# A change to a kernel

A Trainium2 kernel in raw Bass. Each change is traced through the code before it is run; then its result is given, and at the end why.

## The inputs

From the reference program:

~~~python
kernel_name = 'mk_flamingo_gated_d1_seqx_r8_4bc8f0'
~~~

The reference program's inputs, by name, type and shape:

~~~text
x: float32 [32, 64, 512]
ctx_4096: float32 [32, 64, 512]
g_xattn: float32 [1]
g_ffn: float32 [1]
L0_xattn_Wq: float32 [512, 64]
L0_xattn_Wk: float32 [512, 64]
L0_xattn_Wv: float32 [512, 64]
L0_xattn_Wo: float32 [64, 512]
L0_xattn_bo: float32 [64]
L0_xattn_g: float32 [1, 64, 1]
L0_ffn_gate_qweight: int32 [64, 1376]
L0_ffn_gate_scales: float16 [4, 1376]
L0_ffn_gate_zeros: int32 [4, 172]
L0_ffn_up_qweight: int32 [64, 1376]
L0_ffn_up_scales: float16 [4, 1376]
L0_ffn_up_zeros: int32 [4, 172]
L0_ffn_down_qweight: int32 [172, 512]
L0_ffn_down_scales: float16 [11, 512]
L0_ffn_down_zeros: int32 [11, 64]
~~~

## The kernel

This version passes the check below. Parts that the changes do not touch are left out, as marked.

~~~python
from contextlib import ExitStack
import concourse.bass as bass
from concourse import mybir
F32, F32R, BF16, F16, I32 = (mybir.dt.float32, mybir.dt.float32r, mybir.dt.bfloat16, mybir.dt.float16,
                             mybir.dt.int32)
ALU = mybir.AluOpType
ACT = mybir.ActivationFunctionType
AX = mybir.AxisListType
P = 128
BATCH, C, N = 32, 64, 512
HEADS, DH = 8, 64
O = HEADS * DH
OT = O // P
NT = N // P
PAIRS = BATCH // 2
EPS = 1e-5
INTER, GROUP, PACK = 1376, 128, 8
GH = N // GROUP
IT = (INTER + P - 1) // P
ROWS = BATCH * C
CHUNK = 512
CHUNKS = ROWS // CHUNK
TPC = CHUNK // P
XSCALE = 256.0
POOL_CONSTS = 25
DVE_CONSTS = 6
DOWNS = 4
assert IT == DOWNS * (PAIRS // 2 - 2 - GH) + 3
ZW = 16
ZROWS = GH * INTER // PACK // ZW
ZWD = 22
ZROWSD = IT * N // PACK // ZWD
def width(it):
    return min(P, INTER - it * P)
def at_least(p, n):
    return not isinstance(p, int) or p >= n
def moments(pool, stats, work, inv_counts, half_eps, minus_half, step, before):
    count = [0]
    def tt(out, a, b, op):
        ins = pool.tensor_tensor(out, a, b, op)
        count[0] += 1
        if count[0] <= 7:
            ins.then_inc(step, 1)
            pool.wait_ge(step, before + count[0])
        return ins
# ... lines 46 to 53 left out
def attention(nc, x, ctx, g_xattn, wq, wk, wv, wo, bo, g, matrices, xall, stats2, ident, w_gu, d_int,
              ek, ekT, xT_hi, xT_lo, scale_T):
    with ExitStack() as st:
        def sb(name, shape, dt=F32):
            return st.enter_context(nc.sbuf_tensor(name, shape, dt))
        def sem(name):
            return st.enter_context(nc.semaphore(name))
# ... lines 61 to 64 left out
        head_of_row = staging[:, 4 * O:5 * O].rearrange("r (t o) -> r t o", o=P)
        wqT_hi, wqT_lo = sb("wqT_hi", [P, O], F32R), sb("wqT_lo", [P, O], F32R)
        wkT_hi, wkT_lo = sb("wkT_hi", [P, O], F32R), sb("wkT_lo", [P, O], F32R)
        woT = sb("woT", [P, OT, C])
        foldT = sb("foldT", [P, 2, HEADS, C])
        spread = sb("spread", [P, OT, P], F32R)
        minus_spread = sb("minus_spread", [P, OT, P], F32R)
        head_sum = sb("head_sum", [P, 2, 32])
        batch_sum = sb("batch_sum", [P, 32])
# ... lines 74 to 90 left out
        den = sb("den", [P, N])
        den_sq = sb("den_sq", [P, C])
        rden = sb("rden", [P, C])
        rden_parts = sb("rden_parts", [P, 2, C], F32R)
        rden_rows = sb("rden_rows", [P, N], F32R)
        kctxT = sb("kctxT", [P, O])
        fold = sb("fold", [P, 2 * OT, C])
        y0 = sb("y0", [P, N])
# ... lines 99 to 115 left out
        zeros_plus = [nc.dram_tensor(f"zeros_plus{m}", shape, BF16, kind="Internal").ap()
# ... lines 117 to 121 left out
        dve_pair, k_pair, act_pair = (st.enter_context(nc.psum_tensor(f"pair{i}", [P, 2, 512], F32)) for i in range(3))
        small = [st.enter_context(nc.psum_tensor(f"small{i}", [P, 512], F32)) for i in range(2)]
# ... lines 124 to 128 left out
        pool_consts, dve_consts = sem("pool_consts"), sem("dve_consts")
        weights_T, wT_ready, fold_mm, fold_ready = (sem(n) for n in ("weights_T", "wT_ready", "fold_mm", "fold_ready"))
        gate_parts = sem("gate_parts")
        wT_hi_ready, wT_lo_ready = sem("wT_hi_ready"), sem("wT_lo_ready")
        rden_step, norm_step, ss_bounded, bn2_done, yn_ready, rn_mm = (
            sem(n) for n in ("rden_step", "norm_step", "ss_bounded", "bn2_done", "yn_ready", "rn_mm"))
        loaded = [sem("loaded_even"), sem("loaded_odd")]
        ln_stats, pool_step, rstd_ready, xn_ready = (
            sem(n) for n in ("ln_stats", "pool_step", "rstd_ready", "xn_ready"))
        x_hi, x_lo, c_hi, c_lo = (sem(n) for n in ("x_hi", "x_lo", "c_hi", "c_lo"))
        t_mm, k_mm, q_mm, kt_mm, b_mm = (sem(n) for n in ("t_mm", "k_mm", "q_mm", "kt_mm", "b_mm"))
        t_max, k_max, k_exp, kt_evac, q_exp, q_norm = (
            sem(n) for n in ("t_max", "k_max", "k_exp", "kt_evac", "q_exp", "q_norm"))
        d_mm, a_mm, m_mm, qmaxT_mm, ct_mm, f_mm, ss_mm = (
            sem(n) for n in ("d_mm", "a_mm", "m_mm", "qmaxT_mm", "ct_mm", "f_mm", "ss_mm"))
        d_evac, a_evac, m_evac, qmaxT_evac, ct_evac, y_evac, ss_evac = (
            sem(n) for n in ("d_evac", "a_evac", "m_evac", "qmaxT_evac", "ct_evac", "y_evac", "ss_evac"))
        kinv_ready, rden_ready, rn_ready, x1_done = (
            sem(n) for n in ("kinv_ready", "rden_ready", "rn_ready", "x1_done"))
        den_spread, rden_gathered, ss_spread, rn_gathered = (
            sem(n) for n in ("den_spread", "rden_gathered", "ss_spread", "rn_gathered"))
        scales_in, s_cast, sT_mm, sT_ready = sem("scales_in"), sem("s_cast"), sem("sT_mm"), sem("sT_ready")
        ln2_step, xn2_ready, xT_mm, xT_hi_ready, xT_lo_ready = (
            sem(n) for n in ("ln2_step", "xn2_ready", "xT_mm", "xT_hi_ready", "xT_lo_ready"))
# ... lines 153 to 156 left out
        ln2_parts = [(0, PAIRS - 4), (PAIRS - 4, 2), (PAIRS - 2, 1), (PAIRS - 1, 1)]
        def unpacked_in(p, kind):
            if kind < 2:
                return 16 * (p - 1)
            return 16 * (2 * GH + 2 * (p - 1 - 2 * GH) - (1 if isinstance(p, int) and p == PAIRS - 1 else 0))
        block = st.enter_context(nc.Block())
        x_rows = x.rearrange("(p two) c n -> p (two c) n", two=2)
        ctx_rows = ctx.rearrange("(p two) c n -> p (two c) n", two=2)
        def half(b):
            return slice(b * C, (b + 1) * C)
        def masks_made(eng):
            eng.wait_ge(pool_consts, POOL_CONSTS)
            eng.wait_ge(dve_consts, DVE_CONSTS)
        def load_weight_twice(eng, w, dst, done):
            for twice in range(2):
                eng.dma_start(dst[:, :, twice, :], w.rearrange("(t p) c -> p t c", p=P)).then_inc(done, 16)
        @block.sync
        def _(sp):
            def load(p, par):
                sp.dma_start(xall[:, p, :], x_rows[p]).then_inc(loaded[par], 16)
                sp.dma_start(ctx_raw[:, par, :], ctx_rows[p]).then_inc(loaded[par], 16)
            def row(ap):
                return ap.rearrange("(c one) -> c one", one=1)
            load(0, 0)
# ... lines 181 to 198 left out
            sp.dma_start(zeros_plus[2].rearrange("g n -> (g n)").rearrange("(r n) -> r n", n=ZWD * PACK),
                         zero_plus[2 * ZROWS:2 * ZROWS + ZROWSD, :]).then_inc(zplus_out, 16)
            def load_weights(p, kind, k, count):
                qweight = matrices[kind][0]
                cols = qweight.shape[1]
# ... lines 204 to 211 left out
                for c in range(count):
                    words = qweight[bass.ds((k + c) * (GROUP // PACK), rows // PACK), :]
                    sp.dma_start(packed[0:rows, c * cols:(c + 1) * cols],
                                 words.unsqueeze(1).to_broadcast([rows // PACK, PACK, cols])).then_inc(packed_in, 16)
            def step(p, par, project, combine, residual, following=None, more=True):
                if combine:
                    r = p - 1
                    sp.wait_ge(d_evac, r + 1)
                    for grp in range(4):
                        sp.dma_start(den_sq[32 * grp:32 * grp + 32, :],
                                     den[32 * grp:32 * grp + 4, :].rearrange("h (k m) -> h k m", m=C)
                                     ).then_inc(den_spread, 16)
                    sp.wait_ge(rden_ready, r + 1)
                    for b in range(2):
                        for part in range(2):
                            rows = b * C + part * HEADS
                            sp.dma_start(rden_rows[rows:rows + HEADS, :].bitcast(F32).rearrange("r (k m) -> r k m", m=C),
                                         rden_parts[half(b), part, :].bitcast(F32)).then_inc(rden_gathered, 16)
                if residual:
                    r2 = p - 2
                    sp.wait_ge(ss_evac, r2 + 1)
                    for b in range(2):
                        sp.dma_start(ss_sq[half(b), :],
                                     ss_rows[b::32, :].rearrange("q (k m) -> q k m", m=8)).then_inc(ss_spread, 16)
                if residual:
                    sp.wait_ge(rn_ready, 2 * r2 + 2)
                    for part in range(2):
                        sp.dma_start(rn_rows[2 * part:2 * part + 2, :].bitcast(F32).rearrange("b (k m) -> b k m", m=8),
                                     rn_parts[:, part, :].bitcast(F32)).then_inc(rn_gathered, 16)
                if project and more:
                    sp.wait_ge(ct_mm, p + 1)
                    load(p + 2, par)
                if following:
                    load_weights(p + 1, *following)
# ... lines 246 to 265 left out
        def _(pool):
            made = [0]
            def then(ins):
                made[0] += 1
                ins.then_inc(pool_consts, 1)
                pool.wait_ge(pool_consts, made[0])
            def layernorm(p):
                pool.wait_ge(ln_stats, p + 1)
                moments(pool, stats[:, :], ln_work[:, :], inv_counts[:, :], half_eps[:, :], minus_half[:, 0:1], pool_step,
                        7 * p).then_inc(rstd_ready, 1)
                pool.wait_ge(rstd_ready, p + 1)
            def inverse_norm(r):
                pool.wait_ge(ss_bounded, r + 1)
                pool.tensor_tensor(rn_sq[:, :], ss_max[:, :], minus_half[:, :], ALU.pow).then_inc(norm_step, 1)
                pool.wait_ge(norm_step, r + 1)
                pool.tensor_tensor(rn_parts[:, 0, :], rn_sq[:, :], ones[:, :], ALU.mult).then_inc(rn_ready, 1)
                pool.wait_ge(rn_ready, 2 * r + 1)
                pool.tensor_tensor(rn_parts[:, 1, :], rn_sq[:, :], rn_parts[:, 0, :].bitcast(F32),
                                   ALU.subtract).then_inc(rn_ready, 1)
                pool.wait_ge(rn_ready, 2 * r + 2)
            def ctx_low(p, par):
                pool.wait_ge(c_hi, p + 1)
                pool.tensor_tensor(cs_lo[:, par, :], ctx_raw[:, par, :], cs_hi[:, par, :].bitcast(F32),
                                   ALU.subtract).then_inc(c_lo, 1)
            def x_low(p, par):
                pool.wait_ge(x_hi, p + 1)
                pool.tensor_tensor(xs_lo[:, par, :], xn[:, :], xs_hi[:, par, :].bitcast(F32),
                                   ALU.subtract).then_inc(x_lo, 1)
            def step(p, par, residual, following=True):
                if following:
                    ctx_low(p + 1, 1 - par)
                    layernorm(p + 1)
                    x_low(p + 1, 1 - par)
                if residual:
                    inverse_norm(p - 2)
# ... lines 301 to 326 left out
            then(pool.memset(batch_sum[:, :], 0.0))
            for e in range(2):
                for tt in range(2):
                    then(pool.memset(head_sum[half(e), tt, :].rearrange("o (m f) -> o m f", f=4)[:, :, 2 * tt + e],
                                     float(DH) ** 0.5))
                then(pool.memset(batch_sum[half(e), :].rearrange("o (m f) -> o m f", f=2)[:, :, e], 1.0))
            assert made[0] == POOL_CONSTS, made[0]
# ... lines 334 to 338 left out
            step(PAIRS - 2, 0, True)
            def second_moments(part):
                first, count = ln2_parts[part]
                before, work = 9 * part, ln2_work[:, first:first + count, :]
                pool.wait_ge(bn2_done, first + count)
                moments(pool, stats2[:, first:first + count, :], work, inv_counts[:, :].unsqueeze(1).to_broadcast([P, count, 2]),
                        half_eps[:, :].unsqueeze(1).to_broadcast([P, count, 2]),
                        minus_half[:, 0:1].unsqueeze(1).to_broadcast([P, count, 1]), ln2_step, before).then_inc(ln2_step, 1)
                pool.wait_ge(ln2_step, before + 8)
                pool.tensor_scalar(work[..., 6:7], work[..., 7:8], XSCALE, None, ALU.mult).then_inc(ln2_step, 1)
                pool.wait_ge(ln2_step, before + 9)
            second_moments(0)
# ... lines 351 to 356 left out
        def k_slot(b, t):
            return b * OT + t
        @block.scalar
        def _(act):
# ... lines 361 to 363 left out
            def ctx_high(p, i, par):
                act.wait_ge(loaded[par], 32 * (i + 1))
                act.activation(cs_hi[:, par, :], ctx_raw[:, par, :], ACT.Copy).then_inc(c_hi, 1)
            def x_high(p, par):
                act.wait_ge(xn_ready, p + 1)
                act.activation(xs_hi[:, par, :], xn[:, :], ACT.Copy).then_inc(x_hi, 1)
            ctx_high(0, 0, 0)
            act.wait_ge(weights_T, 1)
            act.activation(wqT_hi[:, :], wq_ps, ACT.Copy).then_inc(wT_hi_ready, 1)
            act.wait_ge(weights_T, 2)
            act.activation(wkT_hi[:, :], wk_ps, ACT.Copy, scale=-1.0).then_inc(wT_hi_ready, 1)
            x_high(0, 0)
            act.wait_ge(weights_T, 3)
            act.activation(woT[:, :, :].rearrange("p t c -> p (t c)"), wo_ps[:, 0:OT * C], ACT.Copy).then_inc(wT_ready, 1)
            act.wait_ge(fold_mm, 1)
            act.wait_ge(dve_consts, DVE_CONSTS)
            for b in range(2):
                for e in range(2):
                    act.activation(foldT[half(b), b, e::2, :], f_ps[e][half(b), :].rearrange("c (h d) -> c h d", d=C)[:, e::2, :],
                                   ACT.Copy).then_inc(fold_ready, 1)
            act.wait_ge(pool_consts, POOL_CONSTS)
            act.activation(spread[:, :, :], head_of_row[:, :, :], ACT.Copy).then_inc(wT_ready, 1)
            act.activation(minus_spread[:, :, :], head_of_row[:, :, :], ACT.Copy, scale=-1.0).then_inc(wT_ready, 1)
            act.activation(spread_batch[:, :], batch_of_row[:, :], ACT.Copy).then_inc(wT_ready, 1)
            act.wait_ge(small_in, 16 * 5)
            act.activation(tanh_col[:, :], tanh_col[:, :], ACT.Tanh).then_inc(gate_parts, 1)
            def step(p, i, par, project, combine, residual, last=False, drain=False):
                r = p - 1
                first = isinstance(p, int) and p == 0
                def k_exp_tile(t, b):
                    act.wait_ge(k_max, 4 * p + t + 1)
                    if t == 0 and b == 0 and not first:
                        act.wait_ge(kt_mm, 4 * p)
                        act.wait_ge(kinv_ready, p)
                    act.activation(ek[:, b, t, :], k_pairs[t % 2][:, b, :], ACT.Exp, bias=kneg[:, b, t:t + 1],
                                   scale=-1.0, accum_out=ksum[:, k_slot(b, t):k_slot(b, t) + 1]).then_inc(k_exp, 1)
                def k_transposed(t):
                    act.wait_ge(kt_mm, 4 * p + t + 1)
                    act.activation(ekT[:, t, :, :], act_pair[:, :, :], ACT.Copy).then_inc(kt_evac, 1)
                def q_exp_tile(t):
                    act.wait_ge(q_mm, 4 * p + t + 1)
                    act.activation(eq[:, par, t, :, :], k_pair[:, :, :], ACT.Exp).then_inc(q_exp, 1)
                def denominators():
                    act.wait_ge(d_mm, r + 1)
                    act.activation(den[:, :], small[0][:, :], ACT.Copy).then_inc(d_evac, 1)
                def outputs():
                    act.wait_ge(f_mm, r)
                    act.activation(y0[:, :], small[1][:, :], ACT.Identity, bias=bo_col[:, 0:1]).then_inc(y_evac, 1)
                    act.activation(ysq[:, :], small[1][:, :], ACT.Square, bias=bo_col[:, 0:1]).then_inc(y_evac, 1)
                def context():
                    act.wait_ge(a_mm, r + 1)
                    act.activation(kctxT[:, :], small[0][:, :], ACT.Copy).then_inc(a_evac, 1)
                def squared_norms():
                    act.wait_ge(ss_mm, r)
                    act.activation(ss_rows[:, :], small[1][:, 0:P], ACT.Copy).then_inc(ss_evac, 1)
# ... lines 419 to 471 left out
            def transposed(first, end):
                for k in range(first, end):
                    act.wait_ge(xT_mm, k + 1)
                    act.activation(xT_hi[:, :, k * P:(k + 1) * P], drain_ring[k % 4].rearrange("k (g r) -> k g r", g=GH),
                                   ACT.Copy).then_inc(xT_hi_ready, 1)
# ... lines 477 to 488 left out
        def _(pe):
# ... lines 490 to 501 left out
            last.then_inc(weights_T, 1)
            pe.wait_ge(wT_ready, 1)
            for h in range(HEADS):
                rows = half(h % 2)
# ... lines 506 to 509 left out
            def step(p, i, par, project, combine, residual, drain=False):
                r = p - 1
                qpar = 1 - par
                def t_logits(t):
                    if not project:
                        return
                    if t == 0:
                        pe.wait_ge(x_hi, p + 1)
                        if residual:
                            pe.wait_ge(q_norm, 4 * r)
                        elif combine:
                            pe.wait_ge(t_max, 4 * p)
                    else:
                        pe.wait_ge(t_max, 4 * p + t)
                    for b in range(2):
                        last = pe.matmul(dve_pair[:, b, :], xs_hi[half(b), par, t * P:(t + 1) * P], wqT_hi[half(b), :],
                                         start=True, stop=True)
                    last.then_inc(t_mm, 1)
                def k_logits(t):
                    if not project:
# ... lines 530 to 542 left out
                    for n, (w, c) in enumerate(((wkT_hi, cs_hi), (wkT_lo, cs_hi), (wkT_hi, cs_lo))):
                        for b in range(2):
                            last = pe.matmul(out[:, b, :], w[half(b), cols], c[half(b), par, :], start=(n == 0), stop=(n == 2))
                    last.then_inc(k_mm, 1)
                def output(t):
                    if not residual:
                        return
                    if t == 0:
                        pe.wait_ge(q_norm, 4 * r)
                        pe.wait_ge(m_evac, r)
                        if at_least(p, 3):
                            pe.wait_ge(yn_ready, r - 1)
                        if not drain or combine:
                            pe.wait_ge(ct_evac, r + 1)
# ... lines 557 to 563 left out
                def denominators():
                    if not combine:
                        return
                    pe.wait_ge(q_exp, 4 * r + 4)
                    if at_least(p, 3):
                        pe.wait_ge(yn_ready, r - 1)
                    if isinstance(p, int) and p == 1:
                        pe.wait_ge(pool_consts, POOL_CONSTS)
                    for tt in range(2):
                        for grp in range(4):
# ... lines 574 to 577 left out
                def context(t):
                    if not combine:
                        return
                    if t == 0:
                        pe.wait_ge(kt_evac, 4 * r + 4)
                        pe.wait_ge(ct_evac, r + 1)
                        pe.wait_ge(d_evac, r + 1)
                    for b in range(2):
                        last = pe.matmul(small[0][half(b), :], ctxT[:, t, half(b)], ekT[:, t, b, :],
                                         start=(t == 0), stop=(t == NT - 1))
                    if t == NT - 1:
                        last.then_inc(a_mm, 1)
                def squared_norms():
                    if not residual:
                        return
                    pe.wait_ge(y_evac, 2 * r)
                    for q in range(4):
                        last = pe.matmul(small[1][32 * q:32 * q + 32, 0:P], batch_sum[:, :], ysq[:, q * P:(q + 1) * P],
                                         start=True, stop=True)
                    last.then_inc(ss_mm, 1)
                def q_max_rows():
                    if not project:
                        return
                    pe.wait_ge(t_max, 4 * p + 4)
                    if residual:
                        pe.wait_ge(ss_evac, r)
                    elif combine:
                        pe.wait_ge(ct_evac, r + 1)
                    for t in range(NT):
                        last = pe.transpose(small[1][:, t * P:(t + 1) * P],
                                            qmax[:, t, :, :].rearrange("n b h -> n (b h)"), ident[:, :])
                    last.then_inc(qmaxT_mm, 1)
                def fold_context():
                    if not combine:
                        return
                    pe.wait_ge(a_evac, r + 1)
                    for b in range(2):
                        for t in range(OT):
                            for e in range(2):
                                last = pe.matmul(small[0][half(e), k_slot(b, t) * C:(k_slot(b, t) + 1) * C],
                                                 kctxT[:, t * P + e * DH:t * P + (e + 1) * DH],
                                                 foldT[:, b, 2 * t + e, :], start=True, stop=True)
                    last.then_inc(m_mm, 1)
                def spread_reciprocals(t):
                    if not combine:
                        return
                    if t == 0:
                        pe.wait_ge(rden_gathered, 64 * (r + 1))
                        if project:
                            pe.wait_ge(t_max, 4 * p + 4)
                        else:
                            pe.wait_ge(q_norm, 4 * r)
                    else:
                        pe.wait_ge(q_norm, 4 * r + t)
                    for b in range(2):
                        last = pe.matmul(dve_pair[:, b, :], spread[half(b), t, :], rden_rows[half(b), :],
                                         start=True, stop=True)
                    last.then_inc(b_mm, 1)
                def q_logits(t):
                    if not project:
                        return
                    if t == 0:
                        pe.wait_ge(k_exp, 8 * p + 6)
                        pe.wait_ge(x_lo, p + 1)
                        pe.wait_ge(qmaxT_evac, p + 1)
                        if not combine:
                            pe.wait_ge(wT_ready, 4)
                    else:
                        pe.wait_ge(q_exp, 4 * p + t)
                    cols = slice(t * P, (t + 1) * P)
                    for n, (w, v) in enumerate(((wqT_hi, xs_hi), (wqT_lo, xs_hi), (wqT_hi, xs_lo))):
                        for b in range(2):
                            pe.matmul(k_pair[:, b, :], w[half(b), cols], v[half(b), par, :], start=(n == 0), stop=False)
                    for b in range(2):
                        last = pe.matmul(k_pair[:, b, :], minus_spread[half(b), t, :], qmax_rows[half(b), :],
                                         start=False, stop=True)
                    last.then_inc(q_mm, 1)
                def k_transposed(t):
                    if not project:
                        return
                    if t == 0:
                        pe.wait_ge(k_exp, 8 * p + 8)
                    else:
                        pe.wait_ge(kt_evac, 4 * p + t)
                    for b in range(2):
                        for ot in range(OT):
                            last = pe.transpose(act_pair[:, b, ot * P:(ot + 1) * P], ek[:, b, ot, t * P:(t + 1) * P],
                                                ident[:, :])
                    last.then_inc(kt_mm, 1)
                def ctx_transposed():
                    if not project:
                        return
                    pe.wait_ge(loaded[par], 32 * (i + 1))
                    pe.wait_ge(qmaxT_evac, p + 1)
                    for t in range(NT):
                        last = pe.transpose(small[1][:, t * P:(t + 1) * P], ctx_raw[:, par, t * P:(t + 1) * P], ident[:, :])
                    last.then_inc(ct_mm, 1)
                def spread_inverse_norm():
                    if not residual:
                        return
                    pe.wait_ge(rn_gathered, 32 * r)
                    if combine:
                        pe.wait_ge(m_evac, r + 1)
                    else:
                        pe.wait_ge(yn_ready, r - 1)
                    pe.matmul(small[0][:, :], spread_batch[:, :], rn_rows[:, :], start=True, stop=True).then_inc(rn_mm, 1)
                def ffn_input(*tiles):
                    for k in tiles:
                        if k == 3:
                            pe.wait_ge(s_cast, 1)
                            for it in range(IT):
                                w = width(it)
                                last = pe.transpose(drain_ring[3][0:w, it * 8:(it + 1) * 8], s_rows[:, it * P:it * P + w],
                                                    ident[0:8, 0:8])
                            last.then_inc(sT_mm, 1)
                            pe.wait_ge(sT_ready, 2)
                        if k >= 4:
                            pe.wait_ge(xT_lo_ready, k - 3)
                        pe.wait_ge(xn2_ready, k + 1)
                        for g in range(GH):
                            last = pe.transpose(drain_ring[k % 4][:, g * P:(g + 1) * P], xn2[:, k % 2, g * P:(g + 1) * P],
                                                ident[:, :])
                        last.then_inc(xT_mm, 1)
                if drain:
# ... lines 702 to 705 left out
                    if combine:
# ... lines 707 to 714 left out
                        squared_norms()
                        ffn_input(6, 7)
                        fold_context()
                        spread_reciprocals(0)
                        spread_reciprocals(1)
                        ffn_input(8)
                        spread_reciprocals(2)
                        ffn_input(9)
                        spread_reciprocals(3)
                        ffn_input(10, 11)
                        spread_inverse_norm()
                    else:
# ... lines 727 to 749 left out
                context(3)
                q_max_rows()
                fold_context()
                spread_reciprocals(0)
                q_logits(0)
                k_transposed(0)
                ctx_transposed()
                spread_reciprocals(1)
                q_logits(1)
                k_transposed(1)
                spread_reciprocals(2)
                q_logits(2)
                k_transposed(2)
                spread_inverse_norm()
                spread_reciprocals(3)
                q_logits(3)
                k_transposed(3)
            step(0, 0, 0, True, False, False)
# ... lines 768 to 778 left out
        def _(dve):
            def layernorm_stats(p, i, par):
                dve.wait_ge(loaded[par], 32 * (i + 1))
                if not (isinstance(p, int) and p == 0):
                    dve.wait_ge(rstd_ready, p)
                dve.bn_stats(stats[:, :], xall[:, p, :]).then_inc(ln_stats, 1)
            def layernorm_apply(p):
                dve.wait_ge(rstd_ready, p + 1)
                if not (isinstance(p, int) and p == 0):
                    dve.wait_ge(x_lo, p)
                dve.tensor_scalar(xn[:, :], xall[:, p, :], ln_work[:, 0:1], ln_work[:, 7:8], ALU.subtract,
                                  ALU.mult).then_inc(xn_ready, 1)
            dve.memset(zero_words[:, :], 0).then_inc(dve_consts, 1)
            dve.memset(qmax[:, :, :, :], 0.0).then_inc(dve_consts, 1)
            layernorm_stats(0, 0, 0)
            dve.memset(foldT[:, :, :, :], 0.0).then_inc(dve_consts, 1)
            dve.memset(rden_rows[:, :].bitcast(F32), 0.0).then_inc(dve_consts, 1)
            dve.memset(rn_rows[:, :].bitcast(F32), 0.0).then_inc(dve_consts, 1)
            dve.memset(ss_sq[:, :], 0.0).then_inc(dve_consts, 1)
            layernorm_apply(0)
            for n, (ps, hi, lo, sign) in enumerate(((wq_ps, wqT_hi, wqT_lo, 1.0), (wk_ps, wkT_hi, wkT_lo, -1.0))):
                dve.wait_ge(wT_hi_ready, n + 1)
                dve.scalar_tensor_tensor(out=lo[:, :], in0=ps, scalar=sign, in1=hi[:, :].bitcast(F32), op0=ALU.mult,
                                         op1=ALU.subtract).then_inc(wT_lo_ready, 1)
            dve.wait_ge(zwords_in, 48)
            for e in range(PACK):
# ... lines 805 to 810 left out
            def gates():
                dve.wait_ge(gate_parts, 1)
                dve.tensor_scalar(gate_col[:, :], g_col[:, :], tanh_col[:, 0:1], float(C) ** 0.5, ALU.mult,
                                  ALU.mult).then_inc(gate_parts, 1)
                dve.wait_ge(gate_parts, 2)
                masks_made(dve)
                dve.tensor_scalar(nibble[:, :], lane[:, :], 31, None, ALU.bitwise_and).then_inc(nib, 1)
            def weight_rows(kind, k):
                return width(k) if kind == 2 and isinstance(k, int) else P
            def nibbles(p, kind, k, count):
                word = packed[0:weight_rows(kind, k), 0:count * matrices[kind][0].shape[1]]
                dve.wait_ge(packed_in, unpacked_in(p, kind))
                dve.tensor_scalar(word, word, nibble[0:weight_rows(kind, k), 0:1], 15, ALU.logical_shift_right,
                                  ALU.bitwise_and).then_inc(nib, 1)
            def less_zero(p, kind, k, count, part):
                rows, cols = weight_rows(kind, k), matrices[kind][0].shape[1]
                if kind == 2:
# ... lines 828 to 842 left out
            def step(p, i, par, project, combine, residual, last=False, weights=None, drain=False):
                r, r2 = p - 1, p - 2
                def maxima(t):
                    dve.wait_ge(t_mm, 4 * p + t + 1)
                    dve.tensor_reduce(qmax[:, t, :, 0:HEADS], dve_pair[:, :, :].rearrange("n b (h d) -> n b h d", d=DH),
                                      AX.X, ALU.max).then_inc(t_max, 1)
                    dve.wait_ge(k_mm, 4 * p + t + 1)
                    dve.tensor_reduce(kneg[:, :, t], k_pairs[t % 2][:, :, :], AX.X, ALU.min).then_inc(k_max, 1)
                def normalise(t):
                    dve.wait_ge(b_mm, 4 * r + t + 1)
                    e = eq[:, 1 - par, t, :, :]
                    dve.tensor_tensor(e, e, dve_pair[:, :, :], ALU.mult).then_inc(q_norm, 1)
                def reciprocals():
                    dve.wait_ge(den_spread, 64 * (r + 1))
                    dve.reciprocal(rden[:, :], den_sq[:, :]).then_inc(rden_step, 1)
                    dve.wait_ge(rden_step, 2 * r + 1)
                    if residual:
                        dve.wait_ge(rden_gathered, 64 * r)
                    dve.tensor_copy(rden_parts[:, 0, :], rden[:, :]).then_inc(rden_step, 1)
                    dve.wait_ge(rden_step, 2 * r + 2)
                    dve.tensor_tensor(rden_parts[:, 1, :], rden[:, :], rden_parts[:, 0, :].bitcast(F32),
                                      ALU.subtract).then_inc(rden_ready, 1)
                if project:
                    maxima(0)
                    if not last:
# ... lines 868 to 887 left out
                if residual:
                    dve.wait_ge(ss_spread, 32 * (r2 + 1))
                    dve.tensor_scalar(ss_max[:, :], ss_sq[:, :], 1e-24, None, ALU.max).then_inc(ss_bounded, 1)
                if combine:
                    dve.wait_ge(m_mm, r + 1)
# ... lines 893 to 921 left out
            def ffn_low(k):
                cols = slice(k * P, (k + 1) * P)
                dve.wait_ge(a_mm, PAIRS)
                dve.wait_ge(xT_hi_ready, k + 1)
                dve.tensor_tensor(xT_lo[:, :, cols], drain_ring[k % 4].rearrange("k (g r) -> k g r", g=GH),
                                  xT_hi[:, :, cols], ALU.subtract).then_inc(xT_lo_ready, 1)
            def ffn_input(first, end):
                for k in range(first, end):
                    part = [n for n, (start, _) in enumerate(ln2_parts) if k >= start][-1]
                    dve.wait_ge(ln2_step, 9 * part + 9)
                    if k == 0:
                        dve.wait_ge(ct_mm, PAIRS)
                    if k >= 2:
                        dve.wait_ge(xT_mm, k - 1)
                    dve.tensor_scalar(xn2[:, k % 2, :], xall[:, k, :], ln2_work[:, k, 0:1], ln2_work[:, k, 6:7],
                                      ALU.subtract, ALU.mult).then_inc(xn2_ready, 1)
                    if k >= 2:
                        ffn_low(k - 2)
# ... lines 940 to 958 left out
def feed_forward(nc, xall, w_gu, d_int, xT_hi, xT_lo, scale_T, g_ffn, down_scales, out):
    with ExitStack() as st:
        def sb(name, shape, dt=F32):
            return st.enter_context(nc.sbuf_tensor(name, shape, dt))
        def sem(name):
            return st.enter_context(nc.semaphore(name))
# ... lines 965 to 973 left out
        bank = [st.enter_context(nc.psum_tensor(f"ffn_bank{i}", [P, 512], F32)) for i in range(8)]
# ... lines 975 to 983 left out
        def last_unit(j, it, first):
            if it:
                return j, it - 1, first
            return None if first else (j - 1, IT - 1, isinstance(j, int) and j == 1)
        def two_units_back(j, it, first):
            return last_unit(*last_unit(j, it, first))
        def projected(j, it, first=None):
            return (IT - 1 + TPC) * j + (it + 1 if it < IT - 1 else it + TPC)
        @block.sync
        def _(sp):
            sp.dma_start(tanh_col[:, :], g_ffn.rearrange("(c one) -> c one", one=1).to_broadcast([P, 1])).then_inc(small_in, 16)
            sp.dma_start(d_scale[:, :, :].rearrange("p g n -> p (g n)"),
                         down_scales.rearrange("g n -> (g n)").partition_broadcast(P)).then_inc(d_scale_in, 16)
            out_rows = out.rearrange("(p two) c n -> p (two c) n", two=2)
            with sp.Fori(0, PAIRS) as tile:
                sp.wait_ge(out_ready, tile + 1)
                sp.dma_start(out_rows[tile], xall[:, tile, :]).then_inc(stored, 16)
            sp.wait_ge(stored, 16 * PAIRS)
        @block.gpsimd
        def _(pool):
            def low_part(j, it, first):
                n, w = IT * j + it, width(it)
                pool.wait_ge(in_hi_ready, n + 1)
                if not (first and it < 2):
                    pool.wait_ge(down_mm, projected(*two_units_back(j, it, first)))
                pool.tensor_tensor(in_lo[0:w, it % 3, :], inter[0:w, :], in_hi[0:w, it % 3, :].bitcast(F32),
                                   ALU.subtract).then_inc(in_lo_ready, 1)
# ... lines 1011 to 1019 left out
            def high_down(k):
                act.wait_ge(d_scaled, k + 1)
                act.activation(wd_hi[0:width(k), k, :], wd[0:width(k), k % 2, :], ACT.Copy).then_inc(d_hi, 1)
            def open_sum(j, it, m, first):
                n, w = IT * j + it, width(it)
                act.wait_ge(gu_mm, 8 * n + m + 1)
                if not (first and it < 2):
                    act.wait_ge(inter_ready, n - 1)
                act.activation(acc[0:w, it % 3, m, :], gu_bank[m][0:w, :], ACT.Copy,
                               scale=scale_T[0:w, it, 4 * m:4 * m + 1]).then_inc(s0_done, 1)
            def sigmoid(j, it, first):
                n, w = IT * j + it, width(it)
                act.wait_ge(acc_done, 6 * n + 5)
                if not (first and it == 0):
                    act.wait_ge(inter_ready, n)
                act.activation(act_gate[0:w, :], acc[0:w, it % 3, 0, :], ACT.Silu).then_inc(gs_ready, 1)
            def high_part(j, it, first):
                n, w = IT * j + it, width(it)
                act.wait_ge(inter_ready, n + 1)
                if not (first and it < 2):
                    act.wait_ge(down_mm, projected(*two_units_back(j, it, first)))
                act.activation(in_hi[0:w, it % 3, :], inter[0:w, :], ACT.Copy).then_inc(in_hi_ready, 1)
            def half_precision(j, t):
                act.wait_ge(down_mm, projected(j, IT - 1) - TPC + t + 1)
                act.activation(y16[:, t, :], y_bank[t][:, :], ACT.Copy).then_inc(y16_ready, 1)
# ... lines 1045 to 1105 left out
            def chunk(j, first):
                for it in range(IT):
                    before = last_unit(j, it, first)
                    before = before and last_unit(*before)
                    k = 0
                    for job in range(8):
                        gate_up(j, it, job, first)
                        while before and k < 12 * (job + 1) // 8:
                            down_product(*before, k)
                            k += 1
# ... lines 1116 to 1123 left out
            def add_group(j, it, job):
                n, w, (g, m) = IT * j + it, width(it), divmod(job, 2)
                dve.wait_ge(gu_mm, 8 * n + job + 1)
                if g == 1:
                    dve.wait_ge(s0_done, 2 * n + m + 1)
                else:
                    dve.wait_ge(acc_done, 6 * n + job - 3)
                dve.scalar_tensor_tensor(out=acc[0:w, it % 3, m, :], in0=gu_bank[job % 4][0:w, :],
                                         scalar=scale_T[0:w, it, 4 * m + g:4 * m + g + 1], in1=acc[0:w, it % 3, m, :],
                                         op0=ALU.mult, op1=ALU.add).then_inc(acc_done, 1)
            def activated(j, it, first):
                n, w, buf = IT * j + it, width(it), it % 3
                dve.wait_ge(gs_ready, n + 1)
                dve.wait_ge(acc_done, 6 * n + 6)
                if not (first and it == 0):
                    dve.wait_ge(in_lo_ready, n)
                dve.tensor_tensor(inter[0:w, :], act_gate[0:w, :], acc[0:w, buf, 1, :],
                                  ALU.mult).then_inc(inter_ready, 1)
            def residual(j, t):
                tile = TPC * j + t
                dve.wait_ge(tanh_ready, 1)
                dve.wait_ge(y16_ready, tile + 1)
                dve.scalar_tensor_tensor(out=xall[:, tile, :], in0=y16[:, t, :], scalar=tanh_col[:, 0:1],
                                         in1=xall[:, tile, :], op0=ALU.mult, op1=ALU.add).then_inc(out_ready, 1)
            def scale_down(k):
                w = width(k)
                if k == 0:
                    dve.wait_ge(d_scale_in, 16)
                else:
                    dve.wait_ge(d_lo, k)
                dve.tensor_tensor(wd[0:w, k % 2, :], d_int[0:w, k, :], d_scale[0:w, k, :], ALU.mult).then_inc(d_scaled, 1)
            def low_down(k):
                w = width(k)
                dve.wait_ge(d_hi, k + 1)
                dve.tensor_tensor(wd_lo[0:w, k, :], wd[0:w, k % 2, :], wd_hi[0:w, k, :].bitcast(F32),
                                  ALU.subtract).then_inc(d_lo, 1)
# ... lines 1160 to 1179 left out
_INS = ["x", "ctx_4096", "g_xattn", "g_ffn", "L0_xattn_Wq", "L0_xattn_Wk", "L0_xattn_Wv", "L0_xattn_Wo", "L0_xattn_bo",
        "L0_xattn_g", "L0_ffn_gate_qweight", "L0_ffn_gate_scales", "L0_ffn_gate_zeros", "L0_ffn_up_qweight",
        "L0_ffn_up_scales", "L0_ffn_up_zeros", "L0_ffn_down_qweight", "L0_ffn_down_scales", "L0_ffn_down_zeros"]
def build(nc, x, ctx, g_xattn, g_ffn, wq, wk, wv, wo, bo, g, gate_q, gate_s, gate_z, up_q, up_s, up_z, down_q, down_s,
          down_z, out):
    with ExitStack() as st:
        xall = st.enter_context(nc.sbuf_tensor("xall", [P, PAIRS, N], F32))
        stats2 = st.enter_context(nc.sbuf_tensor("stats2", [P, PAIRS, 6], F32))
        ident = st.enter_context(nc.sbuf_tensor("ident", [P, P], F32))
        w_gu = st.enter_context(nc.sbuf_tensor("w_gu", [P, 2, GH, INTER], BF16))
        d_int = st.enter_context(nc.sbuf_tensor("d_int", [P, IT, N], BF16))
        ek = st.enter_context(nc.sbuf_tensor("ek", [P, 2, OT, N], F32))
        ekT = st.enter_context(nc.sbuf_tensor("ekT", [P, NT, 2, O], F32))
        xT_hi, xT_lo = (t[:, :, :, :].rearrange("p a b c -> p (a b c)").bitcast(F16).rearrange("p (g r) -> p g r", g=GH)
                        for t in (ek, ekT))
        scale_T = st.enter_context(nc.sbuf_tensor("scale_T", [P, IT, 2 * GH], F32))
# ... lines 1196 to 1199 left out
def kernel(**inputs):
    import numpy as np
    import concourse.bacc as bacc
    from concourse.bass_utils import run_bass_kernel_spmd
    nc = bacc.Bacc("TRN2", target_bir_lowering=False, num_devices=1)
    arrays, args = {}, []
    for name in _INS:
        a = np.ascontiguousarray(inputs[name])
        arrays[f"in_{name}"] = a
        args.append(nc.dram_tensor(f"in_{name}", a.shape, mybir.dt.from_np(a.dtype), kind="ExternalInput").ap())
    out = nc.dram_tensor("out_x", (BATCH, C, N), F32, kind="ExternalOutput").ap()
# ... lines 1211 to 1213 left out
~~~

## The check

Each version is built for the chip and then run in the instruction-level simulator with its race detector on. The run must end, and the outputs must be finite and agree with the reference within bounds. A version can fail by a data race, a semaphore race, a deadlock, NaN or inf, wrong values, a read of memory that it has not written, or a refusal by the build. The simulator fills memory that was never written with NaN and refuses most reads of bytes that still belong to an earlier tile. The race detector takes semaphore waits and drains, with what follows from them, as order. Queue order serves between TensorE's matmuls and transposes, except in the row-tile case below; on another engine it does not order a compute instruction's write after an earlier compute instruction's read, whatever the distance. It also counts as data races, when nothing orders them, two engines on one PSUM bank and 32-partition quadrant, reads included; two matmuls from different row tiles of one tiling mode into one bank and quadrant; and two Pool instructions in which different Q7 cores both read or both write the same 16 partitions, the cores being counted from each operand's start partition. A wait on an engine's compute instruction covers its earlier compute instructions. Most reads of SBUF or PSUM bytes last written under another tensor's name are refused, padding included.

## Change 1, to the kernel above

~~~diff
--- before.py
+++ after.py
@@ -23,7 +23,7 @@
 TPC = CHUNK // P
 XSCALE = 256.0
 POOL_CONSTS = 25
-DVE_CONSTS = 6
+DVE_CONSTS = 5
 DOWNS = 4
 assert IT == DOWNS * (PAIRS // 2 - 2 - GH) + 3
 ZW = 16
@@ -67,7 +67,6 @@
         wkT_hi, wkT_lo = sb("wkT_hi", [P, O], F32R), sb("wkT_lo", [P, O], F32R)
         woT = sb("woT", [P, OT, C])
         foldT = sb("foldT", [P, 2, HEADS, C])
-        spread = sb("spread", [P, OT, P], F32R)
         minus_spread = sb("minus_spread", [P, OT, P], F32R)
         head_sum = sb("head_sum", [P, 2, 32])
         batch_sum = sb("batch_sum", [P, 32])
@@ -91,8 +90,8 @@
         den = sb("den", [P, N])
         den_sq = sb("den_sq", [P, C])
         rden = sb("rden", [P, C])
-        rden_parts = sb("rden_parts", [P, 2, C], F32R)
-        rden_rows = sb("rden_rows", [P, N], F32R)
+        rden_spread = sb("rden_spread", [P, 2, OT, N])
+        rden_all = nc.dram_tensor("rden_all", (2, 2, 2, 2 * N), F32, kind="Internal").ap()
         kctxT = sb("kctxT", [P, O])
         fold = sb("fold", [P, 2 * OT, C])
         y0 = sb("y0", [P, N])
@@ -130,13 +129,13 @@
         weights_T, wT_ready, fold_mm, fold_ready = (sem(n) for n in ("weights_T", "wT_ready", "fold_mm", "fold_ready"))
         gate_parts = sem("gate_parts")
         wT_hi_ready, wT_lo_ready = sem("wT_hi_ready"), sem("wT_lo_ready")
-        rden_step, norm_step, ss_bounded, bn2_done, yn_ready, rn_mm = (
-            sem(n) for n in ("rden_step", "norm_step", "ss_bounded", "bn2_done", "yn_ready", "rn_mm"))
+        norm_step, ss_bounded, bn2_done, yn_ready, rn_mm = (
+            sem(n) for n in ("norm_step", "ss_bounded", "bn2_done", "yn_ready", "rn_mm"))
         loaded = [sem("loaded_even"), sem("loaded_odd")]
         ln_stats, pool_step, rstd_ready, xn_ready = (
             sem(n) for n in ("ln_stats", "pool_step", "rstd_ready", "xn_ready"))
         x_hi, x_lo, c_hi, c_lo = (sem(n) for n in ("x_hi", "x_lo", "c_hi", "c_lo"))
-        t_mm, k_mm, q_mm, kt_mm, b_mm = (sem(n) for n in ("t_mm", "k_mm", "q_mm", "kt_mm", "b_mm"))
+        t_mm, k_mm, q_mm, kt_mm = (sem(n) for n in ("t_mm", "k_mm", "q_mm", "kt_mm"))
         t_max, k_max, k_exp, kt_evac, q_exp, q_norm = (
             sem(n) for n in ("t_max", "k_max", "k_exp", "kt_evac", "q_exp", "q_norm"))
         d_mm, a_mm, m_mm, qmaxT_mm, ct_mm, f_mm, ss_mm = (
@@ -145,8 +144,8 @@
             sem(n) for n in ("d_evac", "a_evac", "m_evac", "qmaxT_evac", "ct_evac", "y_evac", "ss_evac"))
         kinv_ready, rden_ready, rn_ready, x1_done = (
             sem(n) for n in ("kinv_ready", "rden_ready", "rn_ready", "x1_done"))
-        den_spread, rden_gathered, ss_spread, rn_gathered = (
-            sem(n) for n in ("den_spread", "rden_gathered", "ss_spread", "rn_gathered"))
+        den_spread, rden_out, rden_in, ss_spread, rn_gathered = (
+            sem(n) for n in ("den_spread", "rden_out", "rden_in", "ss_spread", "rn_gathered"))
         scales_in, s_cast, sT_mm, sT_ready = sem("scales_in"), sem("s_cast"), sem("sT_mm"), sem("sT_ready")
         ln2_step, xn2_ready, xT_mm, xT_hi_ready, xT_lo_ready = (
             sem(n) for n in ("ln2_step", "xn2_ready", "xT_mm", "xT_hi_ready", "xT_lo_ready"))
@@ -222,11 +221,13 @@
                                      den[32 * grp:32 * grp + 4, :].rearrange("h (k m) -> h k m", m=C)
                                      ).then_inc(den_spread, 16)
                     sp.wait_ge(rden_ready, r + 1)
+                    sp.dma_start(rden_all.rearrange("b s e n -> (b s e n)").rearrange("(p m) -> p m", m=C),
+                                 rden[:, :]).then_inc(rden_out, 16)
+                    sp.wait_ge(rden_out, 16 * (r + 1))
                     for b in range(2):
-                        for part in range(2):
-                            rows = b * C + part * HEADS
-                            sp.dma_start(rden_rows[rows:rows + HEADS, :].bitcast(F32).rearrange("r (k m) -> r k m", m=C),
-                                         rden_parts[half(b), part, :].bitcast(F32)).then_inc(rden_gathered, 16)
+                        for e in range(2):
+                            sp.dma_start(rden_spread[half(e), b, :, :].rearrange("p (s t) n -> p s (t n)", s=2),
+                                         rden_all[b, :, e, :].partition_broadcast(C)).then_inc(rden_in, 16)
                 if residual:
                     r2 = p - 2
                     sp.wait_ge(ss_evac, r2 + 1)
@@ -327,7 +328,7 @@
             then(pool.memset(batch_sum[:, :], 0.0))
             for e in range(2):
                 for tt in range(2):
-                    then(pool.memset(head_sum[half(e), tt, :].rearrange("o (m f) -> o m f", f=4)[:, :, 2 * tt + e],
+                    then(pool.memset(head_sum[half(e), tt, :].rearrange("o (m f) -> o m f", f=4)[:, :, 2 * e + tt],
                                      float(DH) ** 0.5))
                 then(pool.memset(batch_sum[half(e), :].rearrange("o (m f) -> o m f", f=2)[:, :, e], 1.0))
             assert made[0] == POOL_CONSTS, made[0]
@@ -382,7 +383,6 @@
                     act.activation(foldT[half(b), b, e::2, :], f_ps[e][half(b), :].rearrange("c (h d) -> c h d", d=C)[:, e::2, :],
                                    ACT.Copy).then_inc(fold_ready, 1)
             act.wait_ge(pool_consts, POOL_CONSTS)
-            act.activation(spread[:, :, :], head_of_row[:, :, :], ACT.Copy).then_inc(wT_ready, 1)
             act.activation(minus_spread[:, :, :], head_of_row[:, :, :], ACT.Copy, scale=-1.0).then_inc(wT_ready, 1)
             act.activation(spread_batch[:, :], batch_of_row[:, :], ACT.Copy).then_inc(wT_ready, 1)
             act.wait_ge(small_in, 16 * 5)
@@ -515,9 +515,7 @@
                         return
                     if t == 0:
                         pe.wait_ge(x_hi, p + 1)
-                        if residual:
-                            pe.wait_ge(q_norm, 4 * r)
-                        elif combine:
+                        if combine:
                             pe.wait_ge(t_max, 4 * p)
                     else:
                         pe.wait_ge(t_max, 4 * p + t)
@@ -567,6 +565,8 @@
                     pe.wait_ge(q_exp, 4 * r + 4)
                     if at_least(p, 3):
                         pe.wait_ge(yn_ready, r - 1)
+                    elif p == 2:
+                        pe.wait_ge(m_evac, r)
                     if isinstance(p, int) and p == 1:
                         pe.wait_ge(pool_consts, POOL_CONSTS)
                     for tt in range(2):
@@ -618,21 +618,6 @@
                                                  kctxT[:, t * P + e * DH:t * P + (e + 1) * DH],
                                                  foldT[:, b, 2 * t + e, :], start=True, stop=True)
                     last.then_inc(m_mm, 1)
-                def spread_reciprocals(t):
-                    if not combine:
-                        return
-                    if t == 0:
-                        pe.wait_ge(rden_gathered, 64 * (r + 1))
-                        if project:
-                            pe.wait_ge(t_max, 4 * p + 4)
-                        else:
-                            pe.wait_ge(q_norm, 4 * r)
-                    else:
-                        pe.wait_ge(q_norm, 4 * r + t)
-                    for b in range(2):
-                        last = pe.matmul(dve_pair[:, b, :], spread[half(b), t, :], rden_rows[half(b), :],
-                                         start=True, stop=True)
-                    last.then_inc(b_mm, 1)
                 def q_logits(t):
                     if not project:
                         return
@@ -641,7 +626,7 @@
                         pe.wait_ge(x_lo, p + 1)
                         pe.wait_ge(qmaxT_evac, p + 1)
                         if not combine:
-                            pe.wait_ge(wT_ready, 4)
+                            pe.wait_ge(wT_ready, 3)
                     else:
                         pe.wait_ge(q_exp, 4 * p + t)
                     cols = slice(t * P, (t + 1) * P)
@@ -715,12 +700,8 @@
                         squared_norms()
                         ffn_input(6, 7)
                         fold_context()
-                        spread_reciprocals(0)
-                        spread_reciprocals(1)
                         ffn_input(8)
-                        spread_reciprocals(2)
                         ffn_input(9)
-                        spread_reciprocals(3)
                         ffn_input(10, 11)
                         spread_inverse_norm()
                     else:
@@ -750,18 +731,14 @@
                 context(3)
                 q_max_rows()
                 fold_context()
-                spread_reciprocals(0)
                 q_logits(0)
                 k_transposed(0)
                 ctx_transposed()
-                spread_reciprocals(1)
                 q_logits(1)
                 k_transposed(1)
-                spread_reciprocals(2)
                 q_logits(2)
                 k_transposed(2)
                 spread_inverse_norm()
-                spread_reciprocals(3)
                 q_logits(3)
                 k_transposed(3)
             step(0, 0, 0, True, False, False)
@@ -792,7 +769,6 @@
             dve.memset(qmax[:, :, :, :], 0.0).then_inc(dve_consts, 1)
             layernorm_stats(0, 0, 0)
             dve.memset(foldT[:, :, :, :], 0.0).then_inc(dve_consts, 1)
-            dve.memset(rden_rows[:, :].bitcast(F32), 0.0).then_inc(dve_consts, 1)
             dve.memset(rn_rows[:, :].bitcast(F32), 0.0).then_inc(dve_consts, 1)
             dve.memset(ss_sq[:, :], 0.0).then_inc(dve_consts, 1)
             layernorm_apply(0)
@@ -849,19 +825,15 @@
                     dve.wait_ge(k_mm, 4 * p + t + 1)
                     dve.tensor_reduce(kneg[:, :, t], k_pairs[t % 2][:, :, :], AX.X, ALU.min).then_inc(k_max, 1)
                 def normalise(t):
-                    dve.wait_ge(b_mm, 4 * r + t + 1)
+                    if t == 0:
+                        dve.wait_ge(rden_in, 64 * (r + 1))
                     e = eq[:, 1 - par, t, :, :]
-                    dve.tensor_tensor(e, e, dve_pair[:, :, :], ALU.mult).then_inc(q_norm, 1)
+                    dve.tensor_tensor(e, e, rden_spread[:, :, t, :], ALU.mult).then_inc(q_norm, 1)
                 def reciprocals():
                     dve.wait_ge(den_spread, 64 * (r + 1))
-                    dve.reciprocal(rden[:, :], den_sq[:, :]).then_inc(rden_step, 1)
-                    dve.wait_ge(rden_step, 2 * r + 1)
                     if residual:
-                        dve.wait_ge(rden_gathered, 64 * r)
-                    dve.tensor_copy(rden_parts[:, 0, :], rden[:, :]).then_inc(rden_step, 1)
-                    dve.wait_ge(rden_step, 2 * r + 2)
-                    dve.tensor_tensor(rden_parts[:, 1, :], rden[:, :], rden_parts[:, 0, :].bitcast(F32),
-                                      ALU.subtract).then_inc(rden_ready, 1)
+                        dve.wait_ge(rden_out, 16 * r)
+                    dve.reciprocal(rden[:, :], den_sq[:, :]).then_inc(rden_ready, 1)
                 if project:
                     maxima(0)
                     if not last:
@@ -1201,7 +1173,7 @@
     import numpy as np
     import concourse.bacc as bacc
     from concourse.bass_utils import run_bass_kernel_spmd
-    nc = bacc.Bacc("TRN2", target_bir_lowering=False, num_devices=1)
+    nc = bacc.Bacc("TRN2", target_bir_lowering=False, num_devices=1, dynamic_dma_scratch_size=2048)
     arrays, args = {}, []
     for name in _INS:
         a = np.ascontiguousarray(inputs[name])
~~~

### Trace

**Step 1. Hunks in order.**
- `DVE_CONSTS` goes from 6 to 5.
- `spread` is removed (4·128·4 = 2048 B per partition).
- `rden_parts` (512 B) and `rden_rows` (2048 B) are removed. `rden_spread` [P,2,4,512] fp32 (16384 B) and DRAM `rden_all` (2,2,2,1024) are added.
- Semaphores `rden_step`, `b_mm` and `rden_gathered` go; `rden_out` and `rden_in` come.
- SP stores `rden` to `rden_all`, waits, then issues four broadcast loads.
- The `head_sum` column changes from `2*tt+e` to `2*e+tt`.
- One `wT_ready` increment goes, and its wait drops from 4 to 3.
- `t_logits` loses its `q_norm` wait; `denominators` gains `m_evac` at p == 2.
- `spread_reciprocals` and its calls are removed, in the drain too.
- The `rden_rows` memset goes.
- `normalise` reads `rden_spread`; `reciprocals` is one instruction.
- `dynamic_dma_scratch_size=2048` is passed to Bacc.

**Step 2. Constant counts.** The printed `dve_consts` increments are `zero_words`, `qmax`, `foldT`, `rn_rows` and `ss_sq`, which makes 5. `wT_ready` is raised by `woT`, `minus_spread` and `spread_batch`, which makes 3, and `q_logits` at step 0 waits for 3. The Pool count stays 25, since only a column changed. Columns 2e+tt over e, tt in {0,1} are 0, 2, 1, 3, so all four are covered once.

**Step 3. Does the new layout put each reciprocal on its head?** `den[32*grp:32*grp+4, :]` becomes 32 rows of 64, so flat `rden` is grp·2048 + row·512 + n, with row = 2e+tt. `rden_all` has strides b 4096, s 2048, e 1024, and its last index is tt·512+n. The sizes agree: 128·64 = 8192 = 2·2·2·1024. The map needs grp = 2b+s. The removed code took `rden_parts[half(b)]`, partitions 64b to 64b+63, as eight heads in order, which is grp 2b then 2b+1. Old row 2tt+e of group s was head 4s+2tt+e. With t = 2s+tt that is head 2t+e, whose channels are partitions `half(e)` of tile t. The destination `rden_spread[half(e), b]` viewed as (s, t n) receives exactly that. Example: b=1, t=3, e=0 is grp 3, row 1, flat 6144+512+n; `rden_all[1,1,0,512+n]` is 4096+2048+512+n. Equal.

**Step 4. Legality and coverage.** Each broadcast has destination [64,2,1024] and source [2,1024] with a leading zero-step dimension of 64. The Trainium skill's DMA page allows a repeating source. The t and n dimensions of the destination are contiguous, so the merge is valid. Four loads over e and b write all 128 partitions and both b. `rden` is full because `den_sq` receives 4·32 rows. `normalise` now has inputs [P,2,512] and [P,2,512], both in SBUF from partition 0, so the quadrants match. No written-bytes gap is found.

**Step 5. RAW chain.** SP waits `rden_ready` r+1, stores, waits `rden_out` 16(r+1), then loads. DVE waits `rden_in` 64(r+1). For r=0: 16, then 64; r=7: 128, 512; r=15: 256, 1024. One store and four loads complete per round, so every wait needs the full counts.

**Step 6. Can round r overwrite data of round r−1?** `rden`: `reciprocals` waits `rden_out` 16r when residual; at p=1 there is no earlier store. `rden_spread`: the loads follow `rden_ready` r+1, raised after DVE's four `normalise` calls of r−1, so the wait covers those reads. `rden_all`: its store follows the same increment, and `normalise` of r−1 had waited `rden_in` 64r, so the old DRAM reads are complete. `den_sq`: the next loads into it follow SP's earlier wait on `rden_ready` r.

**Step 7. In-place eq.** `normalise` overwrites `eq[:, 1-par, t]`, which PE `denominators` reads. Without `b_mm`, is that ordered? `rden_in` follows `rden_ready`, `den_spread`, `d_evac` and `d_mm`, and the last is raised by the denominators. Closed. `output` still waits `q_norm` 4r before using pair r−1. ACT's later `q_exp` write waits `q_mm`, issued after that step's outputs.

**Step 8. dve_pair after the removed wait.** Its remaining printed users in the steps are `t_logits` and `maxima`. At p=1 the wait is `t_max` 4, at p=9 it is 36, and t>0 waits 4p+t. The bank reads are closed.

**Step 9. What else did `q_norm` 4r cover?** `small[0]` is overwritten by `denominators`. At p≥3, `yn_ready` r−1 covers the inverse-norm read of step p−1 and DVE's earlier fold evacuation. At p=2 no inverse norm exists yet; the last reader is the fold evacuation of pair 0, and the added `m_evac` ≥ 1 covers it. A symbolic p makes `at_least` true; the peeled step calls are left out, though the int tests suggest 1 and 2 are ints.

**Step 10. `den` itself.** ACT rewrites `den` after `d_mm` r+1; are SP's reads of round r−1 over? DVE's `den_spread` 64r wait is in `reciprocals`, whose `rden_ready` SP needs before `ss_spread`, and DVE needs `ss_spread` before its `m_mm` wait. In residual steps reciprocals must therefore precede `m_evac` and the later `yn_ready`. For p=2 the same function body puts pair 0's reciprocals before `m_evac` 1. The exact call line is left out. Closed through the waits of step 9.

**Step 11. PE running further ahead.** `k_pair` reuse depends on `q_exp` from the previous step, which the old `q_norm` 4r did not imply, as `spread_reciprocals(3)` preceded `q_logits(3)`; the `k_logits` waits are left out and unchanged. `y0` is guarded by `yn_ready` r−1 in `output`. `small[1]` keeps `ct_evac`, `ss_evac` and `qmaxT_evac`. `fold` is rewritten after `m_mm`, which follows the outputs on PE.

**Step 12. Deadlock.** `normalise(0)` needs only SP's early part of the same step, fed by `reciprocals` earlier on DVE. PE loses waits and gains `m_evac` 1, from step 1. In the drain, `ffn_input(8)` no longer stands behind the `spread_reciprocals` products that DVE needed. No cycle appears.

**Step 13. Space.** The change adds 16384 − 4608 = 11776 B. The scratch falls from 16384 to 2048, releasing 14336 B if the builder returns it. Net demand falls by 2560 B. Whether Pool issues DMAs needing a larger ring is left out; no printed DMA comes from Pool.

**Step 14. Weighing.** No fault survives. The riskiest new access is the SP broadcast into `rden_spread` while DVE may still read the previous pair; `sp.wait_ge(rden_ready, r + 1)` closes it. The remaining risk is the hidden call order and the builder's treatment of the small scratch. The forecast is a pass.

Verdict before the run: it passes the check (chance of passing: 82 in 100).

### Result

The version passed the check. It also gave the right result on a Trainium2 chip.

## Why change 1 passed

A near version failed with a data race:

~~~text
PsumBankConflict: PSUM bank conflict (core 0): PE WRITE(small0) and the earlier DVE READ(small0) both use PSUM bank 6, partitions 0-31, and nothing orders them: the earlier instruction is DVE instruction #44 and engine PE is only synchronized with DVE instructions through #42.
Prior Instruction I-2808 : DVE TensorTensor wait:S[kinv_ready]>=1 out=[dt.float32@fold_set:[[512, 128], [1, 512]]] in=[dt.float32@small0_set:[[512, 128], [1, 512]], dt.float32@kinv_set:[[16, 128], [1, 8], [0, 64]]] op=AluOpType.mult  update:S[m_evac]++1
[cut]
~~~

From that version to this one:

~~~diff
--- before.py
+++ after.py
@@ -566,4 +566,6 @@
                     if at_least(p, 3):
                         pe.wait_ge(yn_ready, r - 1)
+                    elif p == 2:
+                        pe.wait_ge(m_evac, r)
                     if isinstance(p, int) and p == 1:
                         pe.wait_ge(pool_consts, POOL_CONSTS)
~~~

The easiest place to break is `small[0]` at p == 2. `denominators()` writes that bank, and DVE's evacuation of pair 0's fold still reads it. In the old code `t_logits(0)` waited `pe.wait_ge(q_norm, 4 * r)`, which is `q_norm` 4 at p == 2. This likely covered the evacuation, but the DVE call order is left out. The change removes that wait along with the `dve_pair` traffic. `at_least(2, 3)` is false, so `yn_ready` gives nothing either. What remains is `pe.wait_ge(m_evac, r)`, which is `m_evac` 1.

The near version differs only in lacking that branch. Its message names a PE write of small0 against DVE instruction #44, the TensorTensor that reads `small0_set` and updates `m_evac`; PE was synchronized only through #42. The added wait is on exactly that increment. From p == 3 on, `yn_ready` r − 1 does the work.

The deciding rule is that two engines on one PSUM bank and 32-partition quadrant must be ordered. The check states it, the message applies it, and the Trainium skill's PSUM page calls such an overlap a hardware error. The near version on a chip: not run.

The trace in hindsight. The forecast was right. Step 9 decided it: it asked what else `q_norm` 4r had covered and closed p == 2 with the added `m_evac` wait, the very pair in the near message. Recounted: 64 per round on `rden_in`, flat 6144+512+n on both sides, and 16384 − 4608 = 11776 B against 14336 B released.

Steps 9, 10 and 11 rest partly on left-out call order or waits, and step 13 on the builder's use of the scratch. The result settles that the build accepts the space and the 2048-byte scratch, that no race is found in the orders checked, and that the head permutation gives right values. The correct chip run supports the values there too.

To carry over. When a wait is removed together with the buffer it seemed to guard, list every other bank whose reuse it ordered, and test the first trips separately, where guards such as `at_least(p, 3)` are still off.
